# A change to a kernel

A Trainium2 kernel in Tile for eight cores. Each change is traced through the code before it is run; then its result is given, and at the end why.

## The inputs

From the reference program:

~~~python
kernel_name = 'mk_flamingo_gated_d1_seqx_r8_376c1c'
~~~

The reference program's inputs, by name, type and shape, before any split over the cores:

~~~text
x: bfloat16 [4, 256, 256]
ctx_512: bfloat16 [4, 256, 64]
g_xattn: bfloat16 [1]
g_ffn: bfloat16 [1]
L0_xattn_Wq: bfloat16 [2048, 256]
L0_xattn_w_kc_q: bfloat16 [16, 128, 192]
L0_xattn_w_kc_kv: bfloat16 [16, 128, 64]
L0_xattn_W_qr: bfloat16 [16, 192, 64]
L0_xattn_W_kr: bfloat16 [16, 64, 64]
L0_xattn_Wo: bfloat16 [256, 2048]
L0_ffn_in_gamma: bfloat16 [256]
L0_ffn_in_beta: bfloat16 [256]
L0_ffn_agg_w: bfloat16 [256, 256]
L0_ffn_agg_b: bfloat16 [256]
L0_ffn_pn_gamma: bfloat16 [256]
L0_ffn_pn_beta: bfloat16 [256]
L0_ffn_d1_w: bfloat16 [256, 1024]
L0_ffn_d1_b: bfloat16 [1024]
L0_ffn_d2_w: bfloat16 [1024, 256]
L0_ffn_d2_b: bfloat16 [256]
L0_ffn_bc_w: bfloat16 [256, 256]
L0_ffn_bc_b: bfloat16 [256]
L0_ffn_gate_w: bfloat16 [256, 256]
L0_ffn_gate_b: bfloat16 [256]
L0_ffn_out_gamma: bfloat16 [256]
L0_ffn_out_beta: bfloat16 [256]
~~~

## The kernel

This version passes the check below.

~~~python
import numpy as np
import ml_dtypes
from concourse import mybir
import concourse.bass as bass
BF = mybir.dt.bfloat16
F32 = mybir.dt.float32
AF = mybir.ActivationFunctionType
AX = mybir.AxisListType
ALU = mybir.AluOpType
GRP = [list(range(8))]
def input_shard_spec():
    c8 = ("core_a", "core_b", "hbm")
    return {
        "x": (("core_a", "core_b"), "hbm", None),
        "L0_xattn_Wq": (c8, None),
        "L0_xattn_w_kc_q": (c8, None, None),
        "L0_xattn_w_kc_kv": (c8, None, None),
        "L0_xattn_W_qr": (c8, None, None),
        "L0_xattn_W_kr": (c8, None, None),
        "L0_xattn_Wo": (None, c8),
    }
def _consts():
    ident = np.eye(128, dtype=np.float32)
    inv = 1.0 / 10000.0 ** (np.arange(0, 64, 2, dtype=np.float32) / np.float32(64))
    fr = np.arange(256, dtype=np.float32)[:, None] * inv[None, :].astype(np.float32)
    sin = np.repeat(np.sin(fr), 2, axis=-1)
    cos = np.repeat(np.cos(fr), 2, axis=-1)
    sin[:, :32] *= -1.0
    big = np.concatenate([ident, cos.reshape(128, 128), sin.reshape(128, 128)], axis=1)
    return np.ascontiguousarray(big.astype(ml_dtypes.bfloat16))
def kernel(tc, ins, outs):
    nc = tc.nc
    V, S, P, T, Y = nc.vector, nc.scalar, nc.gpsimd, nc.tensor, nc.sync
    out = outs[0]
    ctab = nc.inline_tensor(_consts(), name="ctab")
    def nosync(later, earlier):
        tc.add_manual_dep(later.ins, earlier.ins.name,
                          mybir.DependencyInfo(mybir.DependencyClass.NoSync, mybir.DependencyReason.DATA),
                          reason="order")
    with tc.sbuf_pool(name="sb", bufs=1) as sb, tc.psum_pool(name="pw", bufs=4) as pw, \
            tc.psum_pool(name="px", bufs=2) as px, tc.psum_pool(name="pc", bufs=2) as pc:
        def t_(shape, dt, name):
            return sb.tile(shape, dt, name=name)
        xo = t_([128, 256], BF, "xo")
        cst = t_([128, 384], BF, "cst")
        wq = t_([128, 2, 256], BF, "wq")
        kcq = t_([128, 2, 192], BF, "kcq")
        wqr = t_([96, 2, 2, 64], BF, "wqr")
        wkr = t_([64, 2, 64], BF, "wkr")
        kv = t_([128, 8, 64], BF, "kv")
        wo = t_([128, 2, 256], BF, "wo")
        kckv = t_([128, 2, 64], BF, "kckv")
        vecs = t_([128, 256], BF, "vecs")
        gb = t_([128, 2], BF, "gb")
        aggw = t_([128, 2, 256], BF, "aggw")
        gatew = t_([128, 2, 256], BF, "gatew")
        bcw = t_([128, 2, 256], BF, "bcw")
        d1 = t_([128, 2, 1024], BF, "d1")
        d2 = t_([128, 8, 256], BF, "d2")
        w2 = lambda n: ins["L0_ffn_" + n].rearrange("(c p) f -> p c f", p=128)
        ident = cst[:, 0:128]
        cos = cst[:, 128:256].rearrange("p (c d) -> p c d", c=2)
        sin = cst[:, 256:384].rearrange("p (c d) -> p c d", c=2)
        mhalf = t_([128, 1], F32, "mhalf")
        onesb = t_([128, 128], BF, "onesb")
        kTd = t_([128, 1024], BF, "kTd")
        kTz = t_([128, 2, 1024], BF, "kTz")
        kvd = t_([128, 8, 130], BF, "kvd")
        wqrT = t_([128, 2, 96], BF, "wqrT")
        wkrT = t_([128, 2, 64], BF, "wkrT")
        qlz = t_([128, 4, 32], BF, "qlz")
        tt = t_([128, 2, 2], BF, "tt")
        eps0 = t_([128, 1], F32, "eps0")
        epsc = t_([128, 1], F32, "epsc")
        epsz = t_([128, 1], F32, "epsz")
        tg = t_([128, 2], F32, "tg")
        warm = t_([128, 4], F32, "warm")
        xlg = t_([128, 4], BF, "xlg")
        xag = t_([128, 256], BF, "xag")
        xlall = t_([128, 8, 4], BF, "xlall")
        xall = t_([128, 8, 256], BF, "xall")
        vall = t_([128, 8, 256], BF, "vall")
        plall = t_([128, 8, 2], F32, "plall")
        cxall = t_([128, 8, 128], BF, "cxall")
        fall = t_([128, 8, 256], BF, "fall")
        def rstd_of(var_ap, eps, name):
            ve = t_([128, 1], F32, name + "_ve")
            V.tensor_scalar_add(ve[:], var_ap, eps)
            r = t_([128, 1], F32, name + "_r")
            P.tensor_tensor(r[:], ve[:], mhalf[:], op=ALU.pow)
            return r
        ET = mybir.EngineType
        with tc.collective(replica_groups=GRP, sems=6,
                           shared_outs=[xlall[:], xall[:], vall[:], plall[:], cxall[:], fall[:]]) as cc, \
                tc.manual_schedule(engines={ET.PE, ET.Activation, ET.DVE, ET.Pool, ET.SP}):
            s_l, s_x, s_p, s_v, s_c, s_f = cc.sems
            Y.dma_start(out=xo[:], in_=ins["x"][0])
            S.dma_start(out=wq[:], in_=ins["L0_xattn_Wq"].rearrange("(h k) d -> k h d", k=128))
            Y.dma_start(out=cst[:], in_=ctab[:, :])
            S.dma_start(out=kcq[:], in_=ins["L0_xattn_w_kc_q"].rearrange("h k q -> k h q"))
            Y.dma_start(out=kv[:].rearrange("p (b c) d -> p b c d", c=2),
                        in_=ins["ctx_512"].rearrange("b (p c) d -> p b c d", c=2))
            for c, E_ in ((0, S), (1, Y)):
                E_.dma_start(out=wqr[:, c], in_=ins["L0_xattn_W_qr"][:, c * 96:(c + 1) * 96, :].rearrange("h q r -> q h r"))
            Y.dma_start(out=wkr[:], in_=ins["L0_xattn_W_kr"].rearrange("h d r -> d h r"))
            S.dma_start(out=wo[:], in_=ins["L0_xattn_Wo"].rearrange("(c p) k -> p c k", p=128))
            Y.dma_start(out=kckv[:], in_=ins["L0_xattn_w_kc_kv"].rearrange("h k d -> k h d"))
            S.dma_start(out=aggw[:], in_=w2("agg_w"))
            V.memset(mhalf[:], -0.5)
            V.memset(warm[:], 0.5)
            V.memset(kTz[0:64, 1, :], 0.0)
            V.memset(kTz[64:128, 0, :], 0.0)
            V.memset(onesb[:], 1.0)
            V.memset(kvd[:, :, 128:130], 1.0)
            V.memset(wkrT[:], 0.0)
            V.memset(qlz[:], 0.0)
            V.memset(tt[:], 1.0 / 256.0)
            V.memset(vecs[:], 0.0)
            V.memset(eps0[:], 1e-11 / (1.0 + 1e-6))
            V.memset(epsc[:], 1e-6)
            V.memset(epsz[:], 1e-6)
            S.activation(warm[:, 0:1], mhalf[:], AF.Tanh)
            Y.dma_start(out=gb[:, 0:1], in_=ins["g_xattn"].rearrange("(a b) -> a b", a=1).to_broadcast([128, 1]))
            Y.dma_start(out=gb[:, 1:2], in_=ins["g_ffn"].rearrange("(a b) -> a b", a=1).to_broadcast([128, 1]))
            for i, n in enumerate(["in_gamma", "in_beta", "agg_b", "pn_gamma", "pn_beta", "d2_b", "bc_b", "gate_b",
                                   "out_gamma", "out_beta"]):
                Y.dma_start(out=vecs[i:i + 1, :], in_=ins["L0_ffn_" + n].rearrange("(a b) -> a b", a=1))
            Y.dma_start(out=vecs[10:14, :], in_=ins["L0_ffn_d1_b"].rearrange("(a b) -> a b", a=4))
            Y.dma_start(out=gatew[:], in_=w2("gate_w"))
            Y.dma_start(out=bcw[:], in_=w2("bc_w"))
            st = t_([128, 6], F32, "st")
            V.bn_stats(st[:], xo[:])
            mv = t_([128, 2], F32, "mv")
            V.bn_aggr(mv[:], st[:])
            r0 = rstd_of(mv[:, 1:2], 1e-5, "ln0")
            pxl = px.tile([128, 4], F32, name="pxl", tag="x")
            for c in range(2):
                T.matmul(pxl[:, 2 + c:3 + c], xo[:, c * 128:(c + 1) * 128], ident[:, 127:128], start=True, stop=True)
            x0 = t_([128, 256], BF, "x0")
            V.tensor_scalar(x0[:], xo[:], mv[:, 0:1], r0[:, 0:1], op0=ALU.subtract, op1=ALU.mult)
            pa = [pw.tile([96, 2, 256], F32, name=f"pa{qc}", tag="w") for qc in range(2)]
            for qc in range(2):
                for h in range(2):
                    T.matmul(pa[qc][:, h, :], kcq[:, h, qc * 96:(qc + 1) * 96], wq[:, h, :], start=True, stop=True)
            for c in range(2):
                T.matmul(pxl[:, c:c + 1], x0[:, c * 128:(c + 1) * 128], ident[:, 127:128], start=True, stop=True)
            pxt = px.tile([128, 2, 128], BF, name="pxt", tag="x")
            for c in range(2):
                T.transpose(pxt[:, c, :], x0[:, c * 128:(c + 1) * 128], ident)
            V.tensor_copy(xlg[:], pxl[:])
            V.tensor_copy(xag[:], pxt[:].rearrange("p c f -> p (c f)"))
            n = cc.remote_dma_broadcast_einops(xlall[:], xlg[:], remote_sem=s_l, repeat="R p f -> S p R f")
            cc.wait_inc(s_l, n, acquire=[xlall[:]])
            n = cc.remote_dma_broadcast_einops(xall[:], xag[:], remote_sem=s_x, repeat="R p f -> S p R f")
            cc.wait_inc(s_x, n, acquire=[xall[:]])
            P.dma_start(out=d1[:], in_=w2("d1_w"))
            xv = xall[:].rearrange("p r (c f) -> p r c f", c=2)
            tcs = t_([128, 8, 64], BF, "tcs")
            tsn = t_([128, 8, 64], BF, "tsn")
            kv4 = kv[:].rearrange("p (b c) d -> p b c d", c=2)
            ts4 = tsn[:].rearrange("p (b c) d -> p b c d", c=2)
            bc4 = lambda a, lo, hi: a[:, :, lo:hi].unsqueeze(1).to_broadcast([128, 4, 2, hi - lo])
            V.tensor_mul(ts4[:, :, :, 0:32], kv4[:, :, :, 32:64], bc4(sin, 0, 32))
            V.tensor_mul(ts4[:, :, :, 32:64], kv4[:, :, :, 0:32], bc4(sin, 32, 64))
            pwr = px.tile([128, 2, 128], BF, name="pwr", tag="x")
            for c in range(2):
                T.transpose(pwr[:, c, 0:96], wqr[:, c].rearrange("q h r -> q (h r)"), ident[0:96, 0:96])
            pkr = px.tile([128, 64], BF, name="pkr", tag="x")
            T.transpose(pkr[:], wkr[:].rearrange("d h r -> d (h r)"), ident[0:64, 0:64])
            a1 = t_([96, 2, 2, 256], BF, "a1")
            for qc in range(2):
                S.copy(a1[:, qc], pa[qc][:])
            V.tensor_copy(wqrT[:], pwr[:, :, 0:96])
            for h in range(2):
                V.tensor_copy(wkrT[h * 64:(h + 1) * 64, h, :], pkr[h * 64:(h + 1) * 64, :])
            V.tensor_mul(tcs[:].rearrange("p (b c) d -> p b c d", c=2), kv4, bc4(cos, 0, 64))
            pw2 = px.tile([96, 2, 128], F32, name="pw2", tag="x")
            for qc in range(2):
                T.matmul(pw2[:, qc, :], wqrT[:, qc, :], wkrT[:].rearrange("p h d -> p (h d)"), start=True, stop=True)
            w2s = t_([96, 2, 128], BF, "w2s")
            S.copy(w2s[:], pw2[:])
            for i in range(2):
                V.tensor_add(kvd[:, :, i * 64:(i + 1) * 64], tcs[:], tsn[:])
            pq = px.tile([128, 2, 128], F32, name="pq", tag="x")
            for c in range(2):
                for h in range(2):
                    for qc in range(2):
                        T.matmul(pq[:, c, h * 64:(h + 1) * 64], a1[:, qc, h, c * 128:(c + 1) * 128],
                                 w2s[:, qc, h * 64:(h + 1) * 64], start=(qc == 0), stop=(qc == 1))
            qf = t_([128, 2, 128], BF, "qf")
            S.copy(qf[:], pq[:])
            pwt = pw.tile([128, 2, 2, 128], BF, name="pwt", tag="w")
            for h in range(2):
                for oc in range(2):
                    T.transpose(pwt[:, h, oc, :], wo[:, oc, h * 128:(h + 1) * 128], ident)
            woT = t_([128, 2, 256], BF, "woT")
            V.tensor_copy(woT[:], pwt[:].rearrange("p h o f -> p h (o f)"))
            pkt = pw.tile([128, 1024], BF, name="pkt", tag="w")
            for i in range(8):
                T.transpose(pkt[:, i * 128:(i + 1) * 128], kvd[:, i, 0:128], ident)
            pl_ = px.tile([128, 4], F32, name="pql", tag="x")
            for c in range(2):
                T.matmul(pl_[:], qf[:, c, :], xlall[:, 1:8:2, c], start=(c == 0), stop=(c == 1))
            V.tensor_copy(kTd[:], pkt[:])
            V.tensor_copy(qlz[0:64, :, 0:1], pl_[0:64, :].unsqueeze(2))
            V.tensor_copy(qlz[64:128, :, 1:2], pl_[64:128, :].unsqueeze(2))
            S.copy(kTz[0:64, 0, :], pkt[0:64, :])
            V.tensor_copy(kTz[64:128, 1, :], pkt[64:128, :])
            psl = px.tile([128, 256], F32, name="psl", tag="x")
            for b in range(4):
                T.matmul(psl[b * 32:(b + 1) * 32, :], qlz[:, b, :], kTd[:, b * 256:(b + 1) * 256], start=True, stop=True)
            qT = t_([128, 1024], BF, "qT")
            pqt = [pw.tile([128, 4, 128], F32, name=f"pqt{i}", tag="w") for i in range(2)]
            for n2 in range(2):
                for c in range(2):
                    T.matmul(pqt[n2][:], qf[:, c, :], xv[:, n2 * 4:(n2 + 1) * 4, c, :], start=(c == 0), stop=(c == 1))
            nml = t_([128, 1], F32, "nml")
            V.tensor_reduce(nml[:], psl[:], axis=AX.X, op=ALU.max, negate=True)
            el = t_([128, 256], BF, "el")
            S.activation(el[:], psl[:], AF.Exp, bias=nml[:, 0:1])
            V.tensor_copy(qT[:, 0:512], pqt[0][:].rearrange("p a b -> p (a b)"))
            S.activation(tg[:], gb[:], AF.Tanh)
            pv = px.tile([128, 256], F32, name="pv", tag="x")
            for h in range(2):
                T.matmul(pv[h * 64:(h + 1) * 64, :], kckv[:, h, :], woT[:, h, :], start=True, stop=True)
            pet = px.tile([128, 2, 128], BF, name="pet", tag="x")
            for k in range(2):
                T.transpose(pet[:, k, :], el[:, k * 128:(k + 1) * 128], ident)
            vf = t_([128, 256], BF, "vf")
            S.activation(vf[:], pv[:], AF.Copy, scale=tg[:, 0:1])
            elT = t_([128, 2, 2, 4], BF, "elT")
            V.tensor_copy(elT[:].rearrange("p k h b -> p k b h"),
                          pet[:].rearrange("p k (b j) -> p k b j", j=32)[:, :, :, 0:2])
            S.copy(qT[:, 512:1024], pqt[1][:].rearrange("p a b -> p (a b)"))
            E = t_([128, 8, 2, 256], BF, "E")
            nm = t_([128, 4, 2, 2], BF, "nm")
            exps = []
            def M(b, u):
                psc = pw.tile([128, 2, 256], F32, name="psc", tag="w")
                T.matmul(psc[:], qT[:, (2 * b + u) * 128:(2 * b + u + 1) * 128], kTz[:, :, b * 256:(b + 1) * 256],
                         start=True, stop=True)
                V.tensor_reduce(nm[:, b, u, :], psc[:], axis=AX.X, op=ALU.max, negate=True)
            def X(b, h):
                pst = pw.tile([128, 2, 256], F32, name="pst", tag="w")
                for k in range(2):
                    for u in range(2):
                        o = pst[:, k, u * 128:(u + 1) * 128]
                        T.matmul(o, kTz[:, h, b * 256 + k * 128:b * 256 + (k + 1) * 128],
                                 qT[:, (2 * b + u) * 128:(2 * b + u + 1) * 128], start=True, stop=False)
                        T.matmul(o, nm[:, b, u, h:h + 1].to_broadcast([128, 128]), ident, start=False, stop=True)
                exps.append(S.activation(E[:, 2 * b + h], pst[:], AF.Exp))
            cxn = t_([128, 8, 128], BF, "cxn")
            def N(b):
                pcx = px.tile([128, 2, 2, 65], F32, name="pcx", tag="x")
                for u in range(2):
                    for h in range(2):
                        for k in range(2):
                            T.matmul(pcx[:, u, h, :], E[:, 2 * b + h, k, u * 128:(u + 1) * 128], kvd[:, 2 * b + k, 64:129],
                                     start=(k == 0), stop=(k == 1))
                rb = t_([128, 2, 2, 1], F32, f"rb{b}")
                V.reciprocal(rb[:], pcx[:, :, :, 64:65])
                cn = t_([128, 2, 2, 64], BF, f"cn{b}")
                V.tensor_mul(cn[:], pcx[:, :, :, 0:64], rb[:].to_broadcast([128, 2, 2, 64]))
                pct = px.tile([128, 2, 128], BF, name="pct", tag="x")
                for u in range(2):
                    T.transpose(pct[:, u, :], cn[:, u].rearrange("p h d -> p (h d)"), ident)
                S.copy(cxn[:, 2 * b:2 * b + 2, :], pct[:])
            pcl = px.tile([128, 12], F32, name="pcl", tag="x")
            for k in range(2):
                T.matmul(pcl[:, 4:12], onesb[:], elT[:, k].rearrange("p h b -> p (h b)"), start=(k == 0), stop=(k == 1))
            for h in range(2):
                for b in range(4):
                    for k in range(2):
                        T.matmul(pcl[h * 64:(h + 1) * 64, b:b + 1], kvd[:, 2 * b + k, 0:64], elT[:, k, h, b:b + 1],
                                 start=(k == 0), stop=(k == 1))
            rl = t_([128, 4], F32, "rl")
            for h in range(2):
                V.reciprocal(rl[h * 64:(h + 1) * 64, :], pcl[h * 64:(h + 1) * 64, 4 + 4 * h:8 + 4 * h])
            xl8 = t_([128, 2, 4], F32, "xl8")
            V.tensor_scalar_mul(xl8[:], xlall[:, 1:8:2, 2:4].rearrange("p b c -> p c b"), 0.125)
            cl = t_([128, 4], BF, "cl")
            V.tensor_mul(cl[:], pcl[:, 0:4], rl[:])
            M(0, 0)
            ppl = px.tile([128, 2, 4], F32, name="ppl", tag="x")
            for c in range(2):
                T.matmul(ppl[:, c, :], vf[:, c * 128:(c + 1) * 128], cl[:], start=True, stop=True)
            pls = t_([128, 8, 2], F32, "pls")
            for u in range(2):
                V.tensor_add(pls[:].rearrange("p (b u) c -> p u c b", u=2)[:, u], ppl[:], xl8[:])
            n = cc.remote_dma_broadcast_einops(plall[:], pls[:], remote_sem=s_p, rearrange="R p S f -> S p R f")
            cc.wait_inc(s_p, n, acquire=[plall[:]])
            P.dma_start(out=d2[:], in_=w2("d2_w"))
            n = cc.remote_dma_broadcast_einops(vall[:], vf[:], remote_sem=s_v, repeat="R p f -> S p R f")
            cc.wait_inc(s_v, n, acquire=[vall[:]])
            M(0, 1)
            M(1, 0)
            X(0, 0)
            X(0, 1)
            pvc = px.tile([128, 2, 128], BF, name="pvc", tag="x")
            for c in range(2):
                T.transpose(pvc[:, c, :], vecs[:, c * 128:(c + 1) * 128], ident)
            vcb = t_([128, 2, 16], BF, "vcb")
            vcf = t_([128, 2, 16], F32, "vcf")
            V.tensor_copy(vcb[:], pvc[:, :, 0:16])
            V.tensor_copy(vcf[:], pvc[:, :, 0:16])
            g16 = t_([128, 2, 2], F32, "g16")
            V.tensor_scalar_mul(g16[:, 0, :], vcf[:, :, 0], float(16.0 / np.sqrt(1.0 + 1e-6)))
            V.tensor_scalar_mul(g16[:, 1, :], vcf[:, :, 3], 16.0)
            pca = px.tile([128, 2], F32, name="pca", tag="x")
            for i in range(2):
                for c in range(2):
                    T.matmul(pca[:, i:i + 1], aggw[:, c, i * 128:(i + 1) * 128], vcb[:, c, 1:2], start=(c == 0), stop=(c == 1))
            pc0 = px.tile([128, 8], F32, name="pc0", tag="x")
            for j in range(8):
                for c in range(2):
                    T.matmul(pc0[:, j:j + 1], d1[:, c, j * 128:(j + 1) * 128], vcb[:, c, 4:5], start=(c == 0), stop=(c == 1))
            ca = t_([128, 2], F32, "ca")
            V.tensor_add(ca[:], pca[:], vcf[:, :, 2])
            c0 = t_([128, 4, 2], F32, "c0")
            V.tensor_add(c0[:], pc0[:].rearrange("p (q c) -> p q c", c=2), vcf[:, :, 10:14].rearrange("p c q -> p q c"))
            def ln_stats(src, which, eps_t, name):
                ps = pc.tile([128, 2], F32, name="pss", tag="c")
                for c in range(2):
                    T.matmul(ps[:], tt[:, c, 0:1].to_broadcast([128, 128]), tt[:, c, :], start=(c == 0), stop=(c == 1))
                q = t_([128, 1], F32, name + "q")
                V.scalar_tensor_tensor(q[:], ps[:, 1:2], ps[:, 1:2], eps_t[:], op0=ALU.mult, op1=ALU.subtract)
                tcg = t_([128, 2], BF, name + "t")
                V.scalar_tensor_tensor(tcg[:], src, ps[:, 1:2], g16[:, which, :], op0=ALU.subtract, op1=ALU.mult)
                v = t_([128, 1], F32, name + "v")
                V.scalar_tensor_tensor(v[:], q[:], -256.0, ps[:, 0:1], op0=ALU.mult, op1=ALU.add)
                r = t_([128, 1], F32, name + "r")
                P.tensor_tensor(r[:], v[:], mhalf[:], op=ALU.pow)
                return r, tcg
            th = [t_([128, 2], F32, f"th{k}") for k in range(4)]
            step = {}
            def KA(k):
                r, tcg = ln_stats(th[k][:], 1, epsc, f"k{k}")
                thb = t_([128, 2], F32, f"thb{k}")
                V.tensor_add(thb[:], th[k][:], vcf[:, :, 5])
                pu = pc.tile([128, 8], F32, name="pu", tag="c")
                for j in range(8):
                    for c in range(2):
                        T.matmul(pu[:, j:j + 1], d1[:, c, j * 128:(j + 1) * 128], tcg[:, c:c + 1], start=(c == 0), stop=(c == 1))
                step[k] = (r, thb, pu)
            def KB(k):
                r, thb, pu = step[k]
                hh = t_([128, 8], F32, f"hh{k}")
                V.scalar_tensor_tensor(hh[:], pu[:], r[:, 0:1], c0[:].rearrange("p q c -> p (q c)"), op0=ALU.mult, op1=ALU.add)
                gg = t_([128, 8], BF, f"gg{k}")
                step["g"] = S.activation(gg[:], hh[:], AF.Gelu)
                pdl = pc.tile([128, 2], F32, name="pdl", tag="c")
                for c in range(2):
                    for j in range(8):
                        T.matmul(pdl[:, c:c + 1], d2[:, j, c * 128:(c + 1) * 128], gg[:, j:j + 1], start=(j == 0), stop=(j == 7))
                V.tensor_add(tt[:, :, 0], pdl[:], thb[:])
                if k < 3:
                    V.tensor_add(th[k + 1][:], pdl[:], thb[:])
            M(1, 1)
            yl = t_([128, 2], F32, "yl")
            V.tensor_reduce(yl[:], plall[:].rearrange("p r c -> p c r"), axis=AX.X, op=ALU.add)
            V.tensor_copy(tt[:, :, 0], yl[:])
            X(1, 0)
            X(1, 1)
            M(2, 0)
            sr, ycg = ln_stats(yl[:], 0, eps0, "s")
            pt = pc.tile([128, 2], F32, name="pt", tag="c")
            for i in range(2):
                for c in range(2):
                    T.matmul(pt[:, i:i + 1], aggw[:, c, i * 128:(i + 1) * 128], ycg[:, c:c + 1], start=(c == 0), stop=(c == 1))
            M(2, 1)
            V.scalar_tensor_tensor(tt[:, :, 0], pt[:], sr[:, 0:1], ca[:], op0=ALU.mult, op1=ALU.add)
            V.scalar_tensor_tensor(th[0][:], pt[:], sr[:, 0:1], ca[:], op0=ALU.mult, op1=ALU.add)
            M(3, 0)
            X(2, 0)
            X(2, 1)
            KA(0)
            M(3, 1)
            X(3, 0)
            X(3, 1)
            S.activation(warm[:, 1:2], mhalf[:], AF.Gelu)
            N(0)
            KB(0)
            N(1)
            KA(1)
            N(2)
            KB(1)
            N(3)
            n = cc.remote_dma_broadcast_einops(cxall[:], cxn[:], remote_sem=s_c, rearrange="R p S f -> S p R f")
            cc.wait_inc(s_c, n, acquire=[cxall[:]])
            KA(2)
            pog = pw.tile([128, 2, 256], F32, name="pog", tag="w")
            for i in range(2):
                T.matmul(pog[:, i, :], ident[:, 8 + i:9 + i].to_broadcast([128, 128]), vecs[:], start=True, stop=True)
            og = t_([128, 256], F32, "og")
            S.activation(og[:], pog[:, 0, :], AF.Copy, scale=tg[:, 1:2])
            KB(2)
            po = pw.tile([128, 256], F32, name="po", tag="w")
            for r in range(8):
                T.matmul(po[:], cxall[:, r, :], vall[:, r, :], start=(r == 0), stop=(r == 7))
            y = t_([128, 256], F32, "y")
            V.tensor_add(y[:], po[:], xo[:])
            sty = t_([128, 6], F32, "sty")
            V.bn_stats(sty[:], y[:])
            mvy = t_([128, 2], F32, "mvy")
            V.bn_aggr(mvy[:], sty[:])
            KA(3)
            r1 = rstd_of(mvy[:, 1:2], 1e-5, "ln1")
            x1 = t_([128, 256], BF, "x1")
            V.tensor_scalar(x1[:], y[:], mvy[:, 0:1], r1[:, 0:1], op0=ALU.subtract, op1=ALU.mult)
            px1 = px.tile([128, 2, 128], BF, name="px1", tag="x")
            for c in range(2):
                T.transpose(px1[:, c, :], x1[:, c * 128:(c + 1) * 128], ident)
            x1T = t_([128, 2, 128], BF, "x1T")
            S.copy(x1T[:], px1[:])
            pg = pw.tile([128, 256], F32, name="pg", tag="w")
            T.matmul(pg[:], ident[:, 7:8].to_broadcast([128, 128]), vecs[:], start=True, stop=False)
            for c in range(2):
                T.matmul(pg[:], x1T[:, c, :], gatew[:, c, :], start=False, stop=(c == 1))
            gate = t_([128, 256], F32, "gate")
            S.activation(gate[:], pg[:], AF.Tanh, scale=0.5)
            KB(3)
            V.tensor_scalar(gate[:], gate[:], 0.5, 0.5, op0=ALU.mult, op1=ALU.add)
            S.activation(warm[:, 2:3], warm[:, 3:4], AF.Ln)
            yb = t_([128, 256], F32, "yb")
            V.scalar_tensor_tensor(yb[:], pog[:, 1, :], tg[:, 1:2], y[:], op0=ALU.mult, op1=ALU.add)
            pbc = pc.tile([128, 256], F32, name="pbc", tag="c")
            T.matmul(pbc[:], ident[:, 6:7].to_broadcast([128, 128]), vecs[:], start=True, stop=False)
            for c in range(2):
                T.matmul(pbc[:], tt[:, c, 0:1].to_broadcast([128, 128]), bcw[:, c, :], start=False, stop=(c == 1))
            z = t_([128, 256], F32, "z")
            V.tensor_mul(z[:], pbc[:], gate[:])
            V.tensor_add(z[:], z[:], x1[:])
            stz = t_([128, 6], F32, "stz")
            V.bn_stats(stz[:], z[:])
            mvz = t_([128, 2], F32, "mvz")
            V.bn_aggr(mvz[:], stz[:])
            lz = t_([128, 1], F32, "lz")
            S.activation(lz[:], mvz[:, 1:2], AF.Ln, bias=epsz[:, 0:1])
            r2 = t_([128, 1], F32, "r2")
            S.activation(r2[:], lz[:], AF.Exp, scale=-0.5)
            V.scalar_tensor_tensor(z[:], z[:], mvz[:, 0:1], og[:], op0=ALU.subtract, op1=ALU.mult)
            fin = t_([128, 256], BF, "fin")
            V.scalar_tensor_tensor(fin[:], z[:], r2[:, 0:1], yb[:], op0=ALU.mult, op1=ALU.add)
            n = cc.remote_dma_broadcast_einops(fall[:], fin[:], remote_sem=s_f, repeat="R p f -> S p R f")
            cc.wait_inc(s_f, n, acquire=[fall[:]])
            Y.dma_start(out=out.rearrange("b (u p) f -> p (b u) f", p=128), in_=fall[:])
~~~

## The check

Each version is built for the chip and then run in the instruction-level simulator with its race detector on. The run must end, and the outputs must be finite and agree with the reference within bounds. A version can fail by a data race, a semaphore race, a deadlock, NaN or inf, wrong values, a read of memory that it has not written, or a refusal by the build. The simulator fills memory that was never written with NaN and refuses most reads of bytes that still belong to an earlier tile. Tile gives a tile its slot at its first write; tiles of one tag take their slots in the order in which the code first writes them, while other ready work may be reordered; a deadlock over slots is found when the kernel is built.

## Change 1, to the kernel above

~~~diff
--- before.py
+++ after.py
@@ -72,7 +72,6 @@
         tt = t_([128, 2, 2], BF, "tt")
         eps0 = t_([128, 1], F32, "eps0")
         epsc = t_([128, 1], F32, "epsc")
-        epsz = t_([128, 1], F32, "epsz")
         tg = t_([128, 2], F32, "tg")
         warm = t_([128, 4], F32, "warm")
         xlg = t_([128, 4], BF, "xlg")
@@ -97,20 +96,21 @@
             Y.dma_start(out=xo[:], in_=ins["x"][0])
             S.dma_start(out=wq[:], in_=ins["L0_xattn_Wq"].rearrange("(h k) d -> k h d", k=128))
             Y.dma_start(out=cst[:], in_=ctab[:, :])
-            S.dma_start(out=kcq[:], in_=ins["L0_xattn_w_kc_q"].rearrange("h k q -> k h q"))
+            wqr_in = lambda c: ins["L0_xattn_W_qr"][:, c * 96:(c + 1) * 96, :].rearrange("h q r -> q h r")
+            S.dma_start(out=wqr[:, 0], in_=wqr_in(0))
             Y.dma_start(out=kv[:].rearrange("p (b c) d -> p b c d", c=2),
                         in_=ins["ctx_512"].rearrange("b (p c) d -> p b c d", c=2))
-            for c, E_ in ((0, S), (1, Y)):
-                E_.dma_start(out=wqr[:, c], in_=ins["L0_xattn_W_qr"][:, c * 96:(c + 1) * 96, :].rearrange("h q r -> q h r"))
+            S.dma_start(out=kcq[:], in_=ins["L0_xattn_w_kc_q"].rearrange("h k q -> k h q"))
+            Y.dma_start(out=wqr[:, 1], in_=wqr_in(1))
+            S.activation(warm[:, 0:1], warm[:, 3:4], AF.Tanh)
             Y.dma_start(out=wkr[:], in_=ins["L0_xattn_W_kr"].rearrange("h d r -> d h r"))
-            S.dma_start(out=wo[:], in_=ins["L0_xattn_Wo"].rearrange("(c p) k -> p c k", p=128))
+            Y.dma_start(out=wo[:], in_=ins["L0_xattn_Wo"].rearrange("(c p) k -> p c k", p=128))
             Y.dma_start(out=kckv[:], in_=ins["L0_xattn_w_kc_kv"].rearrange("h k d -> k h d"))
-            S.dma_start(out=aggw[:], in_=w2("agg_w"))
+            V.memset(warm[:], 0.5)
+            V.memset(onesb[:], 1.0)
+            V.memset(kTz[0:64, 1, :], 0.0)
             V.memset(mhalf[:], -0.5)
-            V.memset(warm[:], 0.5)
-            V.memset(kTz[0:64, 1, :], 0.0)
             V.memset(kTz[64:128, 0, :], 0.0)
-            V.memset(onesb[:], 1.0)
             V.memset(kvd[:, :, 128:130], 1.0)
             V.memset(wkrT[:], 0.0)
             V.memset(qlz[:], 0.0)
@@ -118,10 +118,14 @@
             V.memset(vecs[:], 0.0)
             V.memset(eps0[:], 1e-11 / (1.0 + 1e-6))
             V.memset(epsc[:], 1e-6)
-            V.memset(epsz[:], 1e-6)
-            S.activation(warm[:, 0:1], mhalf[:], AF.Tanh)
+            def busy(n, cols=128):
+                pd = pc.tile([128, cols], F32, name="pd", tag="c")
+                for _ in range(n):
+                    T.matmul(pd[:], onesb[:], onesb[:].unsqueeze(1).to_broadcast([128, cols // 128, 128]), start=True, stop=True)
+            busy(7, 512)
             Y.dma_start(out=gb[:, 0:1], in_=ins["g_xattn"].rearrange("(a b) -> a b", a=1).to_broadcast([128, 1]))
             Y.dma_start(out=gb[:, 1:2], in_=ins["g_ffn"].rearrange("(a b) -> a b", a=1).to_broadcast([128, 1]))
+            Y.dma_start(out=aggw[:], in_=w2("agg_w"))
             for i, n in enumerate(["in_gamma", "in_beta", "agg_b", "pn_gamma", "pn_beta", "d2_b", "bc_b", "gate_b",
                                    "out_gamma", "out_beta"]):
                 Y.dma_start(out=vecs[i:i + 1, :], in_=ins["L0_ffn_" + n].rearrange("(a b) -> a b", a=1))
@@ -138,15 +142,15 @@
                 T.matmul(pxl[:, 2 + c:3 + c], xo[:, c * 128:(c + 1) * 128], ident[:, 127:128], start=True, stop=True)
             x0 = t_([128, 256], BF, "x0")
             V.tensor_scalar(x0[:], xo[:], mv[:, 0:1], r0[:, 0:1], op0=ALU.subtract, op1=ALU.mult)
+            for c in range(2):
+                T.matmul(pxl[:, c:c + 1], x0[:, c * 128:(c + 1) * 128], ident[:, 127:128], start=True, stop=True)
+            pxt = px.tile([128, 2, 128], BF, name="pxt", tag="x")
+            for c in range(2):
+                T.transpose(pxt[:, c, :], x0[:, c * 128:(c + 1) * 128], ident)
             pa = [pw.tile([96, 2, 256], F32, name=f"pa{qc}", tag="w") for qc in range(2)]
             for qc in range(2):
                 for h in range(2):
                     T.matmul(pa[qc][:, h, :], kcq[:, h, qc * 96:(qc + 1) * 96], wq[:, h, :], start=True, stop=True)
-            for c in range(2):
-                T.matmul(pxl[:, c:c + 1], x0[:, c * 128:(c + 1) * 128], ident[:, 127:128], start=True, stop=True)
-            pxt = px.tile([128, 2, 128], BF, name="pxt", tag="x")
-            for c in range(2):
-                T.transpose(pxt[:, c, :], x0[:, c * 128:(c + 1) * 128], ident)
             V.tensor_copy(xlg[:], pxl[:])
             V.tensor_copy(xag[:], pxt[:].rearrange("p c f -> p (c f)"))
             n = cc.remote_dma_broadcast_einops(xlall[:], xlg[:], remote_sem=s_l, repeat="R p f -> S p R f")
@@ -250,8 +254,9 @@
                         T.matmul(o, nm[:, b, u, h:h + 1].to_broadcast([128, 128]), ident, start=False, stop=True)
                 exps.append(S.activation(E[:, 2 * b + h], pst[:], AF.Exp))
             cxn = t_([128, 8, 128], BF, "cxn")
-            def N(b):
-                pcx = px.tile([128, 2, 2, 65], F32, name="pcx", tag="x")
+            ctx = {}
+            def N1(b):
+                pcx = pw.tile([128, 2, 2, 65], F32, name="pcx", tag="w")
                 for u in range(2):
                     for h in range(2):
                         for k in range(2):
@@ -261,10 +266,14 @@
                 V.reciprocal(rb[:], pcx[:, :, :, 64:65])
                 cn = t_([128, 2, 2, 64], BF, f"cn{b}")
                 V.tensor_mul(cn[:], pcx[:, :, :, 0:64], rb[:].to_broadcast([128, 2, 2, 64]))
+                ctx[b] = cn
+            def N2(b):
                 pct = px.tile([128, 2, 128], BF, name="pct", tag="x")
                 for u in range(2):
-                    T.transpose(pct[:, u, :], cn[:, u].rearrange("p h d -> p (h d)"), ident)
-                S.copy(cxn[:, 2 * b:2 * b + 2, :], pct[:])
+                    T.transpose(pct[:, u, :], ctx[b][:, u].rearrange("p h d -> p (h d)"), ident)
+                ctx[b] = pct
+            def N3(b):
+                S.copy(cxn[:, 2 * b:2 * b + 2, :], ctx[b][:])
             pcl = px.tile([128, 12], F32, name="pcl", tag="x")
             for k in range(2):
                 T.matmul(pcl[:, 4:12], onesb[:], elT[:, k].rearrange("p h b -> p (h b)"), start=(k == 0), stop=(k == 1))
@@ -294,6 +303,7 @@
             cc.wait_inc(s_v, n, acquire=[vall[:]])
             M(0, 1)
             M(1, 0)
+            M(1, 1)
             X(0, 0)
             X(0, 1)
             pvc = px.tile([128, 2, 128], BF, name="pvc", tag="x")
@@ -318,10 +328,12 @@
             V.tensor_add(ca[:], pca[:], vcf[:, :, 2])
             c0 = t_([128, 4, 2], F32, "c0")
             V.tensor_add(c0[:], pc0[:].rearrange("p (q c) -> p q c", c=2), vcf[:, :, 10:14].rearrange("p c q -> p q c"))
-            def ln_stats(src, which, eps_t, name):
+            def ln_sums():
                 ps = pc.tile([128, 2], F32, name="pss", tag="c")
                 for c in range(2):
                     T.matmul(ps[:], tt[:, c, 0:1].to_broadcast([128, 128]), tt[:, c, :], start=(c == 0), stop=(c == 1))
+                return ps
+            def ln_stats(ps, src, which, eps_t, name):
                 q = t_([128, 1], F32, name + "q")
                 V.scalar_tensor_tensor(q[:], ps[:, 1:2], ps[:, 1:2], eps_t[:], op0=ALU.mult, op1=ALU.subtract)
                 tcg = t_([128, 2], BF, name + "t")
@@ -333,21 +345,29 @@
                 return r, tcg
             th = [t_([128, 2], F32, f"th{k}") for k in range(4)]
             step = {}
-            def KA(k):
-                r, tcg = ln_stats(th[k][:], 1, epsc, f"k{k}")
+            def K_stats(k, ps):
+                r, tcg = ln_stats(ps, th[k][:], 1, epsc, f"k{k}")
                 thb = t_([128, 2], F32, f"thb{k}")
                 V.tensor_add(thb[:], th[k][:], vcf[:, :, 5])
+                step[k] = [r, thb, tcg]
+            def K_up(k):
+                tcg = step[k][2]
                 pu = pc.tile([128, 8], F32, name="pu", tag="c")
                 for j in range(8):
                     for c in range(2):
                         T.matmul(pu[:, j:j + 1], d1[:, c, j * 128:(j + 1) * 128], tcg[:, c:c + 1], start=(c == 0), stop=(c == 1))
-                step[k] = (r, thb, pu)
-            def KB(k):
-                r, thb, pu = step[k]
+                step[k].append(pu)
+            def K_act(k):
+                r, thb, _, pu = step[k]
                 hh = t_([128, 8], F32, f"hh{k}")
                 V.scalar_tensor_tensor(hh[:], pu[:], r[:, 0:1], c0[:].rearrange("p q c -> p (q c)"), op0=ALU.mult, op1=ALU.add)
+                step[k].append(hh)
+            def K_gelu(k):
                 gg = t_([128, 8], BF, f"gg{k}")
-                step["g"] = S.activation(gg[:], hh[:], AF.Gelu)
+                S.activation(gg[:], step[k][4][:], AF.Gelu)
+                step[k].append(gg)
+            def K_down(k):
+                thb, gg = step[k][1], step[k][5]
                 pdl = pc.tile([128, 2], F32, name="pdl", tag="c")
                 for c in range(2):
                     for j in range(8):
@@ -355,45 +375,64 @@
                 V.tensor_add(tt[:, :, 0], pdl[:], thb[:])
                 if k < 3:
                     V.tensor_add(th[k + 1][:], pdl[:], thb[:])
-            M(1, 1)
             yl = t_([128, 2], F32, "yl")
+            M(2, 0)
             V.tensor_reduce(yl[:], plall[:].rearrange("p r c -> p c r"), axis=AX.X, op=ALU.add)
             V.tensor_copy(tt[:, :, 0], yl[:])
             X(1, 0)
+            ps = ln_sums()
+            M(2, 1)
+            sr, ycg = ln_stats(ps, yl[:], 0, eps0, "s")
             X(1, 1)
-            M(2, 0)
-            sr, ycg = ln_stats(yl[:], 0, eps0, "s")
             pt = pc.tile([128, 2], F32, name="pt", tag="c")
             for i in range(2):
                 for c in range(2):
                     T.matmul(pt[:, i:i + 1], aggw[:, c, i * 128:(i + 1) * 128], ycg[:, c:c + 1], start=(c == 0), stop=(c == 1))
-            M(2, 1)
+            M(3, 0)
             V.scalar_tensor_tensor(tt[:, :, 0], pt[:], sr[:, 0:1], ca[:], op0=ALU.mult, op1=ALU.add)
             V.scalar_tensor_tensor(th[0][:], pt[:], sr[:, 0:1], ca[:], op0=ALU.mult, op1=ALU.add)
-            M(3, 0)
             X(2, 0)
+            ps = ln_sums()
+            M(3, 1)
+            K_stats(0, ps)
             X(2, 1)
-            KA(0)
-            M(3, 1)
+            K_up(0)
             X(3, 0)
+            N1(0)
             X(3, 1)
+            K_act(0)
             S.activation(warm[:, 1:2], mhalf[:], AF.Gelu)
-            N(0)
-            KB(0)
-            N(1)
-            KA(1)
-            N(2)
-            KB(1)
-            N(3)
+            N2(0)
+            N1(1)
+            N2(1)
+            N1(2)
+            K_gelu(0)
+            N3(0)
+            N3(1)
+            K_down(0)
+            ps = ln_sums()
+            N2(2)
+            N3(2)
+            K_stats(1, ps)
+            K_up(1)
+            N1(3)
+            K_act(1)
+            N2(3)
+            N3(3)
+            K_gelu(1)
             n = cc.remote_dma_broadcast_einops(cxall[:], cxn[:], remote_sem=s_c, rearrange="R p S f -> S p R f")
             cc.wait_inc(s_c, n, acquire=[cxall[:]])
-            KA(2)
+            K_down(1)
+            ps = ln_sums()
+            K_stats(2, ps)
+            K_up(2)
             pog = pw.tile([128, 2, 256], F32, name="pog", tag="w")
             for i in range(2):
                 T.matmul(pog[:, i, :], ident[:, 8 + i:9 + i].to_broadcast([128, 128]), vecs[:], start=True, stop=True)
             og = t_([128, 256], F32, "og")
             S.activation(og[:], pog[:, 0, :], AF.Copy, scale=tg[:, 1:2])
-            KB(2)
+            K_act(2)
+            K_gelu(2)
             po = pw.tile([128, 256], F32, name="po", tag="w")
             for r in range(8):
                 T.matmul(po[:], cxall[:, r, :], vall[:, r, :], start=(r == 0), stop=(r == 7))
@@ -401,28 +440,32 @@
             V.tensor_add(y[:], po[:], xo[:])
             sty = t_([128, 6], F32, "sty")
             V.bn_stats(sty[:], y[:])
+            K_down(2)
+            ps = ln_sums()
             mvy = t_([128, 2], F32, "mvy")
             V.bn_aggr(mvy[:], sty[:])
-            KA(3)
+            K_stats(3, ps)
             r1 = rstd_of(mvy[:, 1:2], 1e-5, "ln1")
+            K_up(3)
+            yb = t_([128, 256], F32, "yb")
+            V.scalar_tensor_tensor(yb[:], pog[:, 1, :], tg[:, 1:2], y[:], op0=ALU.mult, op1=ALU.add)
+            K_act(3)
+            K_gelu(3)
             x1 = t_([128, 256], BF, "x1")
             V.tensor_scalar(x1[:], y[:], mvy[:, 0:1], r1[:, 0:1], op0=ALU.subtract, op1=ALU.mult)
+            K_down(3)
             px1 = px.tile([128, 2, 128], BF, name="px1", tag="x")
             for c in range(2):
                 T.transpose(px1[:, c, :], x1[:, c * 128:(c + 1) * 128], ident)
             x1T = t_([128, 2, 128], BF, "x1T")
-            S.copy(x1T[:], px1[:])
+            V.tensor_copy(x1T[:], px1[:])
             pg = pw.tile([128, 256], F32, name="pg", tag="w")
             T.matmul(pg[:], ident[:, 7:8].to_broadcast([128, 128]), vecs[:], start=True, stop=False)
             for c in range(2):
                 T.matmul(pg[:], x1T[:, c, :], gatew[:, c, :], start=False, stop=(c == 1))
             gate = t_([128, 256], F32, "gate")
             S.activation(gate[:], pg[:], AF.Tanh, scale=0.5)
-            KB(3)
             V.tensor_scalar(gate[:], gate[:], 0.5, 0.5, op0=ALU.mult, op1=ALU.add)
-            S.activation(warm[:, 2:3], warm[:, 3:4], AF.Ln)
-            yb = t_([128, 256], F32, "yb")
-            V.scalar_tensor_tensor(yb[:], pog[:, 1, :], tg[:, 1:2], y[:], op0=ALU.mult, op1=ALU.add)
             pbc = pc.tile([128, 256], F32, name="pbc", tag="c")
             T.matmul(pbc[:], ident[:, 6:7].to_broadcast([128, 128]), vecs[:], start=True, stop=False)
             for c in range(2):
@@ -434,10 +477,7 @@
             V.bn_stats(stz[:], z[:])
             mvz = t_([128, 2], F32, "mvz")
             V.bn_aggr(mvz[:], stz[:])
-            lz = t_([128, 1], F32, "lz")
-            S.activation(lz[:], mvz[:, 1:2], AF.Ln, bias=epsz[:, 0:1])
-            r2 = t_([128, 1], F32, "r2")
-            S.activation(r2[:], lz[:], AF.Exp, scale=-0.5)
+            r2 = rstd_of(mvz[:, 1:2], 1e-6, "ln2")
             V.scalar_tensor_tensor(z[:], z[:], mvz[:, 0:1], og[:], op0=ALU.subtract, op1=ALU.mult)
             fin = t_([128, 256], BF, "fin")
             V.scalar_tensor_tensor(fin[:], z[:], r2[:, 0:1], yb[:], op0=ALU.mult, op1=ALU.add)
~~~

### Trace

1. Hunks in diff order.
- `epsz` tile dropped.
- Loads: `wqr[:, 0]` and `kcq` swap places on S; `wo` and `aggw` move to Y; the Tanh warm-up moves up and now reads `warm[:, 3:4]` instead of `mhalf`.
- Memsets reordered: `warm`, `onesb`, `kTz`, `mhalf`. The `epsz` memset goes.
- `busy(7, 512)` added: a `pd` tile, tag `c`, [128, 512] F32, one bank.
- `pxl`/`pxt` matmuls move before `pa`.
- `N` split into `N1` (`pcx` now tag `w`), `N2` (`pct`, tag `x`) and `N3` (ScalarE copy).
- `M(1, 1)` moves up; `ln_sums` splits from `ln_stats`; `KA`/`KB` split into five parts carried in the list `step[k]`.
- Main sequence interleaved anew.
- Tail: `yb` earlier, `x1T` copy on VectorE, Ln warm-up removed, `r2` by `rstd_of`.

2. DMA moves. `wqr_in(0)` and `wqr_in(1)` are the same slices as the old loop: `c * 96:(c + 1) * 96` gives 0:96 and 96:192. `wo`, `aggw` and `kcq` keep their source views. Each load is traced before its first reader (`wo` before `pwt`, `aggw` before `pca`), so Tile orders them by data. This closes.

3. The moved warm-up. The new line is `S.activation(warm[:, 0:1], warm[:, 3:4], AF.Tanh)`. It stands after `Y.dma_start(out=wqr[:, 1], ...)` and before `Y.dma_start(out=wkr[:], ...)`. Who writes `warm[:, 3:4]` before it? The tile comes from `warm = t_([128, 4], F32, "warm")`, which only names it. The writers of `warm` are this activation (column 0), `V.memset(warm[:], 0.5)`, and the later Gelu warm-up (column 1). The memset is printed four statements below the activation: after `wkr`, `wo` and `kckv`.

4. Could the memset still run first? VectorE and ScalarE are separate queues, so without ordering either could lead. Tile, however, tracks dependencies from the order of the trace. Here the read of column 3 precedes the write of columns 0:4, so the tracked edge is write-after-read, together with write-after-write on column 0: the memset waits for the activation. The scheduled order is therefore fixed as read first. In the passing version the warm-up read `mhalf` after `V.memset(mhalf[:], -0.5)`, giving a true read-after-write edge. The change swaps that for a read with no producer.

5. What does the read find? Column 3 of `warm` is F32, 4 bytes on each of 128 partitions. The pool has `bufs=1` and each name is its own tag, so `warm` has no earlier tile whose data it could inherit legitimately. No DMA or memset writes those bytes beforehand; the tile has not even had its first write when this instruction reads it, since its own output to column 0 is that first write. The simulator's memory holds its NaN fill there. The read is of never-written memory, on every core and every schedule.

6. Does the result matter? Column 0 is then overwritten by the 0.5 memset and nothing reads it, so no output would be poisoned by a tanh of NaN. The fault is the read itself, which the check names as a failure on its own. NaN on the way is a second description of the same event.

7. `busy(7, 512)`. The operand `onesb` is written by `V.memset(onesb[:], 1.0)` above the call. `pd` is 512 × 4 = 2048 bytes, one bank, within the matmul limit of 512 columns in the Trainium skill's PSUM page. The moving operand is `onesb[:].unsqueeze(1).to_broadcast([128, 4, 128])`, 512 columns against the 2-D output `pd[:]`. Is the shape mismatch refused? The element counts agree; whether the builder also compares ranks is not shown. It remains a small doubt. All seven matmuls use `start=True, stop=True` on one engine, and nothing reads `pd`, so its slot is free after the last.

8. Slots of tag `x`. `pxl` and `pxt` are two tiles; `pwr` waits for `V.tensor_copy(xlg[:], pxl[:])`, traced earlier. Later `N2(0)` and `N2(1)` hold two `pct`. `N3(0)` and `N3(1)` are traced before `N2(2)`, and ScalarE reaches them after `K_gelu(0)`, which needs `K_act(0)` and so `K_up(0)`, all earlier on PE and VectorE. `N2(3)` reuses the slot that `N3(1)` frees. No cycle.

9. Slots of tag `w`, four. The late sequence is X(2,0), M(3,1), X(2,1), X(3,0), N1(0), X(3,1), N1(1), N1(2), N1(3), `pog`, `po`, `pg`. Even if each tile had to wait for the tile four before it, N1(0) would need X(2,0)'s Exp; X(3,1) M(3,1)'s reduce; N1(1) X(2,1)'s Exp; N1(2) X(3,0)'s Exp; N1(3) N1(0)'s multiply. `pog` would then follow X(3,1)'s Exp, `po` N1(1), and `pg` N1(2). Every release is an earlier instruction in its engine's stream. `pcx` is 2·2·65·4 = 1040 bytes, inside a bank.

10. Are all `nm` values ready for X? M(1,0) and M(1,1) precede X(0,0), so they precede X(1,*). M(2,0) and M(2,1) precede X(2,0); M(3,0) and M(3,1) precede X(3,0). Closed.

11. Slots of tag `c`, two: `pd`, `pss`, `pt`, `pss`, `pu`, `pdl`, `pss`, and so on. The second `pss` needs the three reads in `ln_stats(ps, yl[:], ...)`, traced before it. `pu` for k=0 needs the two writes from `pt`, traced before `ln_sums`. For k=1, `pss` waits for `K_act(0)` and `pu` for the adds of `K_down(0)`; the last trip is `pdl` for k=3 after `K_stats(3)`, then `pbc` after `K_act(3)`. Closed.

12. List positions: `K_stats` stores [r, thb, tcg], `K_up` appends `pu` (3), `K_act` unpacks four and appends `hh` (4), `K_gelu` reads `[4]` and appends `gg` (5), `K_down` reads `[1]` and `[5]`. Correct for k = 0 through 3. The `th[k + 1]` writes come before their `K_stats`, and `tt` is updated before each `ln_sums`.

13. Tail. `rstd_of(mvz[:, 1:2], 1e-6, "ln2")` gives (var + 1e-6)^-0.5, equal to exp(-0.5·ln(var + 1e-6)); the pow runs on GpSimd over SBUF tiles, and the names are fresh. `yb` reads `pog`, `tg` and `y`, all written earlier. `x1T` from PSUM on VectorE with an SBUF output is allowed by the access table. The removed Ln lines were the only users of `epsz`.

14. Weighing. The certain fault is the moved Tanh warm-up, which reads `warm[:, 3:4]` before any instruction writes it, with the memset ordered behind it. It is met near the start of the run. The rank mismatch in `busy` is only a possible build refusal. The forecast is a read of never-written memory.

Verdict before the run: it reads memory that it has not written, or goes out of bounds (chance of passing: 4 in 100).

### Result

The version read memory that it had not written, or went out of bounds.

~~~text
concourse.bass_interp.WorkerFailure: Worker process crashed during simulation: 3 (exit code 1), 5 (exit code 1), 6 (exit code 1), 7 (exit code 1), 8 (exit code 1)
Worker 3 raised RuntimeError: Attempt to read data for sbuf tensor warm_134 (id: 34) accessed memory that's uninitialized
(The other workers' errors are in this exception's `raised`, and on stderr.)
~~~

## Trying a fix

Steps 3 to 5 found this fault: `warm_134` (id: 34), reported by worker 3, is the tile `warm`, whose column 3 the moved Tanh reads unwritten. The repair can write it first; tracing the existing memset just ahead keeps the warm-up's early place.

~~~diff
--- before.py
+++ after.py
@@ -103,9 +103,9 @@
             S.dma_start(out=kcq[:], in_=ins["L0_xattn_w_kc_q"].rearrange("h k q -> k h q"))
             Y.dma_start(out=wqr[:, 1], in_=wqr_in(1))
+            V.memset(warm[:], 0.5)
             S.activation(warm[:, 0:1], warm[:, 3:4], AF.Tanh)
             Y.dma_start(out=wkr[:], in_=ins["L0_xattn_W_kr"].rearrange("h d r -> d h r"))
             Y.dma_start(out=wo[:], in_=ins["L0_xattn_Wo"].rearrange("(c p) k -> p c k", p=128))
             Y.dma_start(out=kckv[:], in_=ins["L0_xattn_w_kc_kv"].rearrange("h k d -> k h d"))
-            V.memset(warm[:], 0.5)
             V.memset(onesb[:], 1.0)
             V.memset(kTz[0:64, 1, :], 0.0)
~~~

The memset now precedes the Tanh in the trace, so the read of column 3 waits for a real producer. It was already first among the VectorE memsets and depends on nothing, so no cycle or extra space arises. The run reached simulation, so the build accepted the slots and the `busy` matmul; its differing ranks could still trip the simulator, and later numeric or race faults may have been hidden. A pass is likely. Chance of passing: 90 in 100.

The patched version passed the check.

The pass confirms that the read of column 3 was the only thing the check held against this version; the patched version was not run on a chip. The patch cures the fault: the Tanh now waits for a real write. It gives up only the Tanh's freedom to start without waiting for VectorE, and keeps its early place right behind ScalarE's loads. Moving the Tanh below the memset would also do.

## Why change 1 failed

The deciding rule, that a read of never-written memory fails, comes from the check. Tile takes dependencies from the order of the code, so a memset traced after a read is ordered behind it and cannot be its source.

In the kernel first shown the warm-up stood after the memsets and read `mhalf`, which `V.memset(mhalf[:], -0.5)` had filled.

A chip would likely not be harmed: column 0, the only result, is overwritten by the memset and read by nothing, and the code uses the activation only as a warm-up. No chip run shows this.

The trace in hindsight. Steps 3 to 5 decided it. Step 6 rightly finds that the tanh result reaches no output. Step 9 counts its tiles rightly: the four tiles of tag `w` before `pog` are X(3,1) to N1(3), so the tile four before is X(3,1) for `pog`, N1(1) for `po` and N1(2) for `pg`. The patched version keeps `busy(7, 512)` and passes, which settles step 7's doubt about rank.

To carry over. When an instruction is moved earlier or given a new operand, even a warm-up whose result nothing uses, check that instructions above it in the code write everything it reads; a write further down is ordered after the read and supplies nothing.
